# A change to a kernel

A Trainium2 kernel in raw Bass. Each change is traced through the code before it is run; then its result is given, and at the end why.

## The inputs

From the reference program:

~~~python
kernel_name = 'mk_lm_tower_d1_tok_ids256_r4_009238'
~~~

The reference program's inputs, by name, type and shape:

~~~text
x: int32 [8, 512]
L0_tok_base_embeddings: float32 [8000, 64]
L0_tok_rule_transform: float32 [100, 64, 64]
L0_tok_token_rules: int32 [8000]
L0_attn_Q: float32 [8, 32, 64]
L0_attn_K: float32 [8, 32, 64]
L0_attn_VO: float32 [8, 64, 64]
L0_ffn_Wg: float32 [64, 8]
L0_ffn_bg: float32 [8]
L0_ffn_bias: float32 [8]
L0_ffn_W1: float32 [8, 64, 128]
L0_ffn_b1: float32 [8, 128]
L0_ffn_W2: float32 [8, 128, 64]
L0_ffn_b2: float32 [8, 64]
~~~

## The kernel

This version passes the check below. Parts that the changes do not touch are left out, as marked.

~~~python
from contextlib import ExitStack
from itertools import chain
import numpy as np
import concourse.bass as bass
from concourse import mybir
COPIES = 8
def shape_constants():
    p = np.arange(128)
    eye = np.eye(128)
    before = (p[:, None] < p[None, :]).astype(np.float64)
    ramp = np.broadcast_to(p[None, :], (128, 128))
    cols = np.stack([p, p + 128], axis=1)
    c = np.arange(8)
    earlier = np.broadcast_to((c[None, :] < c[:, None]).reshape(1, 64), (128, 64))
    copy = (p % COPIES)[:, None]
    return np.concatenate([eye, before, ramp, cols, earlier, copy], axis=1).astype(np.float32)
def packed_weights(Q, K, VO, Wg, bg, gbias, W1, b1, W2, b2):
    H, R, D = Q.shape
    NE, _, HID = W1.shape
    half = [m.reshape(2, H // 2 * R, D) for m in (Q, K)]
    wqk = np.concatenate([h.transpose(2, 0, 1).reshape(D, -1) for h in half], axis=1)
    w1 = W1.transpose(1, 0, 2).reshape(D, -1)
# ... lines 23 to 33 left out
def lm_tower_kernel(nc, ids_in, table, rules, weights, consts, out, dims):
    F32, F32R, BF16, I32 = mybir.dt.float32, mybir.dt.float32r, mybir.dt.bfloat16, mybir.dt.int32
    ALU, ACT, AX = mybir.AluOpType, mybir.ActivationFunctionType, mybir.AxisListType
    B, T, VOCAB, D, NR, H, R, NE, HID = dims
    ROW = table.shape[1]
    J = T // 128
    NC = B * J
    QC = 8
    NQ = NC // QC
    TS = 64
    SHIFT = 6
    GT = 512 // TS
    FIRST = 2 * J
    SPAN = ((0, FIRST), (FIRST, NC))
    NG = [-(-(NR + ((hi - lo) * 128 - 1) // TS) // GT) for lo, hi in SPAN]
    BASE = (0, NG[0])
    TOTAL = NG[0] + NG[1]
    PAIRS = [[g] if g + 1 == end else [g, g + 1] for base, n in zip(BASE, NG) for end in (base + n,)
             for g in range(base, base + n, 2)]
    NP0 = -(-NG[0] // 2)
    XNR, XAR = 2, 3
    NE_IN = 8
    AHEAD = 3
    WARM = 10
    NPAIR = H // 2
    EPS = 1e-5
    SC = 1.0 / float(D) ** 0.5
    NSTAY = 2 * NPAIR * D + NPAIR * D + NE * D + NE + NE // 2 + 3 * NE
    NLOAD = 4 * 128 + NE * HID
    LEAD = 12
    ctx = ExitStack()
    with ctx:
        def sb(name, shape, dt=F32):
            return ctx.enter_context(nc.sbuf_tensor(name, shape, dt))
        def sem(name):
            return ctx.enter_context(nc.semaphore(name))
        bank = [ctx.enter_context(nc.psum_tensor(f"bank{i}", [128, 512], F32)) for i in range(8)]
        emb_sorted = [nc.dram_tensor(f"emb_sorted{i}", (NG[i] * 512, D), F32, kind="Internal").ap() for i in range(2)]
        y_sorted = [nc.dram_tensor(f"y_sorted{i}", (NG[i] * 512, D), F32, kind="Internal").ap() for i in range(2)]
        NPROB = 4
        cst = sb("cst", [128, 387 + QC * QC])
        ident, before_f, ramp_f, part_f = cst[:, 0:128], cst[:, 128:256], cst[:, 256:384], cst[:, 384:386]
        copy_f = cst[:, 386 + QC * QC:387 + QC * QC]
        earlier = cst[:, 386:386 + QC * QC].rearrange("p (c k) -> p c k", k=QC)
        before = sb("before", [128, 128], BF16)
# ... lines 79 to 125 left out
        trow = sb("trow", [1, 2, 128], I32)
# ... lines 127 to 129 left out
        with ExitStack() as part:
            front = part.enter_context(nc.sbuf_tensor("front", [128, 4 * H * 512], F32))
# ... lines 132 to 134 left out
            def tb(name, shape, dt=F32):
                return part.enter_context(nc.sbuf_tensor(name, shape, dt))
# ... lines 137 to 149 left out
        with ExitStack() as part:
            qs = part.enter_context(nc.sbuf_tensor("qs", [97, 2, H, 512], F32R))
            ks = part.enter_context(nc.sbuf_tensor("ks", [97, 2, H, 512], F32R))
            prob = part.enter_context(nc.sbuf_tensor("prob", [128, NPROB, 2, 512], F32))
        names = """scatters_issued xa_set xn2_ready stack_0 stack_1 stack_2 stack_3 cst_in ids_in
            rules_in w_in zero_set zeroed_0 zeroed_1 ids_ok oh_ok cons_ok rz_ok ranked pos_ok trule_ok trowed trow_ok
            scattered_0 scattered_1 eT_ps eT_ok y_ps y_ok xn_ready xa_ready w_h ones_ok w_ok xT_ps x_hi xs_ready
            xT2_ps x2_hi xs2_ready proj_ps qk_hi qk_lo ks_one s_ps mx_done mt_ps negm_ready m_in
# ... lines 158 to 160 left out
        S = {n: sem(n) for n in names}
# ... lines 162 to 165 left out
        RING = 2
        XT, PROJ, MT, RT, VO_STEPS = 4, (5, 6, 7, 8), (13, 5), 6, (9, 11, 13, 14)
        XT2, GATE, UP, DOWN, BACK = 7, 8, (9, 10, 11, 12, 13, 14, 15, 15), (12, 15, 15), (1, 2, 3, 4)
        def last_products(k):
            def down(b):
                return [("down", b, p) for p in range(NE // 2)]
            def back(b, tiles):
                return [("back", b, j) for j in tiles]
            def up(b, experts):
                return [("up", b, e) for e in experts]
            def vo(i):
                return [("vo", B - 1, i)]
            return {0: [("down", B - 3, 3), ("xT2", B - 2, 0)],
                    1: back(B - 3, (0, 1)) + [("gate", B - 2, 0)],
                    2: back(B - 3, (2, 3)) + [("rt", B - 1, 0)],
                    3: up(B - 2, (0,)) + vo(0) + up(B - 2, (1,)),
                    4: vo(1) + up(B - 2, (2, 3)),
                    5: vo(2) + up(B - 2, (4,)),
                    6: vo(3) + up(B - 2, (5,)),
                    7: up(B - 2, (6, 7)),
                    8: down(B - 2) + back(B - 2, (0, 1)),
                    9: back(B - 2, (2, 3)),
                    10: [("xT2", B - 1, 0), ("gate", B - 1, 0)],
                    11: up(B - 1, (0, 1)), 12: up(B - 1, (2, 3)), 13: up(B - 1, (4, 5)), 14: up(B - 1, (6, 7)),
                    15: down(B - 1) + back(B - 1, range(J))}[k]
        X_AT = {(0, XT), (1, 10), (2, 12)} | {(nb, XT) for nb in range(3, B)}
        R_AT = [(-1, 9 + g) for g in range(7)] + [(0, g // 2) for g in range(13)]
        def proj_at(nb):
            return {1: (11, 12, 13, 14), 2: (13, 14, 15, 15)}.get(nb, PROJ)
        def aux_at(b, k):
            todo = []
            if b == B:
                return last_products(k)
            if k == 0 and 0 <= b - 3 < B:
                todo.append(("down", b - 3, 3))
            if k == MT[1] and 0 <= b < B:
                todo.append(("mt", b, 1))
            if k in BACK and 0 <= b - 3 < B:
                todo.append(("back", b - 3, BACK.index(k)))
            if (b + 2, k) in X_AT:
                todo.append(("xT", b + 2, 0))
            todo += [("proj", b + 2, i) for i in range(4) if 0 <= b + 2 < B and proj_at(b + 2)[i] == k]
            if k == XT2 and 0 <= b - 2 < B:
                todo.append(("xT2", b - 2, 0))
            if k == RT and 0 <= b - 1 < B:
                todo.append(("rt", b - 1, 0))
            if k == GATE and 0 <= b - 2 < B:
                todo.append(("gate", b - 2, 0))
            if k == MT[0] and 0 <= b + 1 < B:
                todo.append(("mt", b + 1, 0))
            if k in VO_STEPS and 0 <= b - 1 < B:
                todo.append(("vo", b - 1, VO_STEPS.index(k)))
            if 0 <= b - 2 < B:
                todo += [("up", b - 2, e) for e in range(NE) if UP[e] == k]
                todo += [("down", b - 2, p) for p in range(3) if DOWN[p] == k]
            for g in range(TOTAL - BASE[1] + 1):
                if R_AT[g] == (b, k):
                    todo += [("rT", BASE[1] + g, 0)] if g < NG[1] else []
                    todo += [("rule", BASE[1] + g - 1, 0)] if g else []
            return todo
        order = [a for b in range(-2, B + 1) for k in range(16) for a in aux_at(b, k)]
        slot = {a: n for n, a in enumerate(order)}
        def ring(a):
            return bank[6 + slot[a] % RING]
        def drained(eng, a):
            n = slot[a] - RING
            if n < 0:
                return
            kind, b, i = order[n]
            if kind == "rT":
# ... lines 236 to 242 left out
            if kind == "vo":
                eng.wait_ge(S["vo_used"], J * b + i + 1)
            if kind == "xT":
                eng.wait_ge(S["xs_ready"], b + 1)
            if kind == "proj":
# ... lines 248 to 260 left out
        def folded(eng, a):
            if term[a] >= 2:
                kind, b, i = sums[term[a] - 2]
                eng.wait_ge(S["h1_ready" if kind == "vo" else "h2_ready"], J * b + i + 1)
        def s_units(b, k):
            nb, kk = divmod(16 * b + k + LEAD, 16)
            return [(nb, 2 * kk), (nb, 2 * kk + 1)] if 0 <= nb < B else []
        gate_exps = [(b + 2, 15) for b in range(B - 2)] + [(B, 5), (B, 14)]
        NST = 3
        es = [t.rearrange("(g p s) d -> p g (s d)", p=128, s=4) for t in emb_sorted]
        ys = [t.rearrange("(g h m s) d -> g m h (s d)", h=2, m=TS, s=4) for t in y_sorted]
        def load_pair(eng, n):
            i = n >= NP0
            g, at_ = PAIRS[n][0] - BASE[i], 2 * n % NE_IN
            w = len(PAIRS[n])
            eng.dma_start(e_in[:, at_:at_ + w, :], es[i][:, g:g + w, :]).then_inc(e_in_sem[i][n % (NE_IN // 2)], 16)
        def store_group(eng, g):
            i = g >= NG[0]
            eng.dma_start(ys[i][g - BASE[i]], y_out[:, g % 4, :].rearrange("m (h n) -> m h n", h=2)).then_inc(y_out_sem[i][g % 4], 16)
        def store_sent(eng, g):
            if g >= 0:
                i = g >= NG[0]
                eng.wait_ge(y_out_sem[i][g % 4], 16 * len(range(g, BASE[i] - 1, -4)))
        def loaded(g):
            n, r = next((n, p.index(g)) for n, p in enumerate(PAIRS) if g in p)
            return n, 2 * n % NE_IN + r
        block = ctx.enter_context(nc.Block())
        @block.sync
        def _(sp):
            sp.dma_start(ids[:, 0, :], ids_in).then_inc(S["ids_in"], 16)
            sp.dma_start(cst[:], consts).then_inc(S["cst_in"], 16)
            sp.dma_start(r_sb[0:D, :], rules).then_inc(S["rules_in"], 16)
            sp.wait_ge(e_got[0], 16 * QC)
            sp.dma_start(stay[:], weights[:, 0:NSTAY]).then_inc(S["w_in"], 16)
            sp.dma_start(load, weights[:, NSTAY:NSTAY + NLOAD]).then_inc(S["w_in"], 16)
            sp.wait_ge(S["scattered_0"], 16 * FIRST)
            for n in range(NP0 + AHEAD):
                if n < NP0:
# ... lines 299 to 309 left out
            def stack(b, g):
                if g == 0:
                    sp.wait_ge(S["qk_lo"], 4 * b + 4)
                if b >= 2:
                    sp.wait_ge(S["exp_done"], 32 * (b - 2) + 8 * (g + 1))
                for s, src in enumerate((qk_h, qk_l, qk_h)):
                    sp.dma_start(qs[32 * s:32 * s + 32, b % 2, 2 * g:2 * g + 2, :].bitcast(F32),
                                 src[32 * g:32 * g + 32, 0:2, :].bitcast(F32)).then_inc(S[f"stack_{g}"], 16)
                for s, src in enumerate((qk_h, qk_h, qk_l) if b else ()):
                    sp.dma_start(ks[32 * s:32 * s + 32, b % 2, 2 * g:2 * g + 2, :].bitcast(F32),
                                 src[32 * g:32 * g + 32, 2:4, :].bitcast(F32)).then_inc(S[f"stack_{g}"], 16)
            def max_row(b, half):
                sp.wait_ge(S["negm_ready"], 2 * b + half + 1)
                sp.dma_start(qs[96:97, b % 2, 4 * half:4 * half + 4, :].rearrange("o h (t n) -> o (h t) n", n=128).bitcast(F32),
                             negm[:, half, :].bitcast(F32)).then_inc(S["m_in"], 16)
                sp.wait_ge(S["m_in"], 32 * b + 16 * half + 16)
            for b in range(-2, B + 1):
# ... lines 327 to 344 left out
                if 0 <= b + 2 < B:
                    stack(b + 2, 2)
                for done in range(B - 3, B) if b == B else range(b - 3, b - 2) if b >= 3 else ():
                    sp.wait_ge(S["h2_ready"], J * (done + 1))
                    sp.dma_start(out[done].rearrange("(p j) d -> p j d", j=J),
# ... lines 350 to 352 left out
        def _(pool):
            pool.wait_ge(S["ids_ok"], 1)
            def fetch(chunks):
                for c in chunks:
                    nc.gpsimd.indirect_dma_start(etok[:, c, :], None, table,
                                                 bass.IndirectOffsetOnAxis(ap=ids[:, 1, c:c + 1], axis=0)).then_inc(e_got[c // QC], 16)
            def place(i, chunks):
                for c in chunks:
                    if c % QC == 0:
                        pool.wait_ge(S["pos_ok"], c // QC + 1)
                    nc.gpsimd.indirect_dma_start(emb_sorted[i], bass.IndirectOffsetOnAxis(ap=pos[:, c:c + 1], axis=0),
                                                 etok[:, c, 0:D], None).then_inc(S[f"scattered_{i}"], 16)
                    if c == 2:
                        nc.gpsimd.memset(mark[:], 0.0).then_inc(S["scatters_issued"], 1)
            def bring(i, b):
                for c in range(b * J, (b + 1) * J):
                    nc.gpsimd.indirect_dma_start(hbuf[:, c, :], None, y_sorted[i],
                                                 bass.IndirectOffsetOnAxis(ap=pos[:, c:c + 1], axis=0)).then_inc(y_loaded[b], 16)
            def values(b):
                pool.wait_ge(S["xn_ready"], b + 1)
                if b >= XAR:
                    pool.wait_ge(S["pv_done"], 16 * (b + 1 - XAR))
                nc.gpsimd.tensor_copy(xa[:, b % XAR, :, 1:D], xn[:, b % XNR, :, 0, 1:D]).then_inc(S["xa_ready"], 1)
            fetch(range(FIRST + 10))
            pool.wait_ge(S["zeroed_0"], 16 * 3)
            place(0, range(FIRST))
            fetch(range(FIRST + 10, NC))
            nc.gpsimd.memset(xa[:], 1.0).then_inc(S["xa_set"], 1)
            pool.wait_ge(S["xa_set"], 1)
            for g in range(NG[0] - 4, NG[0]):
                store_sent(pool, g)
            bring(0, 0)
            pool.wait_ge(S["zeroed_1"], 16 * 4)
            place(1, range(FIRST, FIRST + QC))
            bring(0, 1)
            values(0)
            place(1, range(FIRST + QC, NC))
            pool.wait_ge(S["scattered_1"], 16 * (NC - FIRST))
            for n in range(NP0, len(PAIRS) + AHEAD):
                if n < len(PAIRS):
                    if n >= NE_IN // 2:
                        pool.wait_ge(S["eT_ps"], PAIRS[n - NE_IN // 2][-1] + 1)
                    load_pair(pool, n)
                if n == NP0 + 1:
                    values(1)
                for g in PAIRS[n - AHEAD] if n >= NP0 + AHEAD else ():
                    pool.wait_ge(S["y_ok"], g + 1)
                    store_group(pool, g)
            for g in range(TOTAL - 4, TOTAL):
                store_sent(pool, g)
            for b in range(2, B):
                bring(1, b)
            n = 0
            def fold(a_, done, ready):
                nonlocal n
                _, b, i = a_
                c = J * b + i
                pool.wait_ge(S[done], c + 1)
                v, a = vtmp[:, term[a_] % 2, :], acc[:, term[a_] % 2, :]
                src = v
                width = 4 * D
# ... lines 414 to 422 left out
            for b in range(-2, B + 1):
                if 2 <= b + 2 < B:
                    values(b + 2)
                for k in range(16):
                    for a in aux_at(b, k):
# ... lines 428 to 432 left out
        def _(act):
            act.wait_ge(S["zero_set"], 1)
            for i, parts in enumerate((3, 4)):
                if i:
                    act.wait_ge(e_got[0], 16 * QC)
                flat = emb_sorted[i].rearrange("(z p s) d -> z p (s d)", z=parts, p=128)
                for z in range(parts):
# ... lines 440 to 453 left out
            for b in range(-2, B + 1):
                for k in range(16):
# ... lines 456 to 469 left out
                    if k % 4 == 3 and 0 <= b < B:
                        pair = k // 4
                        act.wait_ge(S["pv_done"], 16 * b + k + 1)
                        if b >= 2:
                            act.wait_ge(S["vo_ps"], J * (b - 1))
                            act.wait_ge(S["srow_in"], 32 * (b - 1))
                        nc.scalar.copy(ctxT[:, b % 2, pair, :], bank[5][:]).then_inc(S["ctx_copied"], 1)
                    for a in aux_at(b, k):
                        kind, ab, i = a
# ... lines 479 to 518 left out
                    if (b, k) in gate_exps:
                        act.wait_ge(S["gd_ready"], gate_exps.index((b, k)) + 1)
                        nc.scalar.activation(gs[:, 5, :], gs[:, 4, :], ACT.Exp).then_inc(S["ge_ready"], 1)
        @block.vector
        def _(dve):
            V = nc.vector
            linked = [0]
            def link(ins):
                linked[0] += 1
                ins.then_inc(S["dve_chain"], 1)
                dve.wait_ge(S["dve_chain"], linked[0])
            def wrap_clamp(f, tmp, size):
                link(V.tensor_scalar(tmp, f, 0.0, float(size), ALU.is_lt, ALU.mult))
                link(V.tensor_tensor(f, f, tmp, ALU.add))
                link(V.tensor_scalar(f, f, 0.0, float(size - 1), ALU.max, ALU.min))
# ... lines 534 to 547 left out
            def look(i, q):
                c0, c1 = q * QC, (q + 1) * QC
                lo = SPAN[i][0]
                rf, rt = rule[:, 0, c0:c1], rule[:, 1, c0:c1]
                dve.wait_ge(e_got[q], 16 * QC)
                link(V.tensor_copy(rf, etok[:, c0:c1, D].bitcast(I32)))
                wrap_clamp(rf, rt, NR)
                yield
                V.tensor_tensor(oh[:, c0 - lo:c1 - lo, :], ramp_f[:, 0:NR].unsqueeze(1).to_broadcast([128, QC, NR]),
                                rf.unsqueeze(2).to_broadcast([128, QC, NR]), ALU.is_equal).then_inc(S["oh_ok"], 1)
                dve.wait_ge(S["oh_ok"], q + 1)
                yield
                w = c1 - lo
                link(V.tensor_tensor(same[:, :, 0:w], rule[:, 0, lo:c1].unsqueeze(1).to_broadcast([128, QC, w]),
                                     rf.unsqueeze(2).to_broadcast([128, QC, w]), ALU.is_equal))
                link(V.tensor_tensor(same[:, :, w - QC:w], same[:, :, w - QC:w], earlier, ALU.mult))
                yield
                link(V.tensor_reduce(rank[:, c0:c1], same[:, :, 0:w], AX.X, ALU.add))
                link(V.tensor_copy(rule_i[:, c0:c1], rf))
            cum, tot = bank[4][:, 0:NR], bank[5][:, 0:NR]
            more, ends, first, key = (cnt[:, i, :] for i in range(4))
            def starts(i):
                dve.wait_ge(S["ranked"], i + 1)
                link(V.tensor_scalar(cnt_i[:, 0, :], tot, 1.0, -1.0, ALU.max, ALU.add))
                link(V.tensor_scalar(cnt_i[:, 1, :], cnt_i[:, 0, :], SHIFT, None, ALU.logical_shift_right))
                link(V.tensor_copy(more, cnt_i[:, 1, :]))
                link(V.tensor_tensor_scan(ends, more, zero_nr[:], 0.0, ALU.add, ALU.add))
                link(V.tensor_tensor(first, ends, more, ALU.subtract))
                link(V.scalar_tensor_tensor(key, first, float(B * T), cum, ALU.mult, ALU.add))
            def slots(i, q):
                c0, c1 = q * QC, (q + 1) * QC
                lo = SPAN[i][0]
                both, nth, ahead, at_in, past, gap, tile_, hi, mid, low, two = (slot_i[:, j, :] for j in range(11))
                link(V.tensor_tensor(sel[:], oh[:, c0 - lo:c1 - lo, :], key.unsqueeze(1).to_broadcast([128, QC, NR]), ALU.mult))
                link(V.tensor_reduce(slot_f[:], sel[:], AX.X, ALU.add))
                link(V.tensor_tensor(both, slot_f[:], rank[:, c0:c1], ALU.add))
                link(V.tensor_scalar(nth, both, SHIFT, (B * T >> SHIFT) - 1, ALU.logical_shift_right, ALU.bitwise_and))
                link(V.tensor_scalar(ahead, both, (B * T).bit_length() - 1, None, ALU.logical_shift_right))
                link(V.tensor_scalar(at_in, both, TS - 1, 2, ALU.bitwise_and, ALU.logical_shift_left))
                link(V.tensor_tensor(past, nth, ahead, ALU.add))
                link(V.scalar_tensor_tensor(gap, past, float(NR - 1), rule_i[:, c0:c1], ALU.add, ALU.subtract))
                link(V.scalar_tensor_tensor(past, nth, 1.0, gap, ALU.min, ALU.mult))
                link(V.tensor_tensor(tile_, past, rule_i[:, c0:c1], ALU.add))
                link(V.tensor_scalar(hi, tile_, 2, 8, ALU.logical_shift_right, ALU.logical_shift_left))
                link(V.tensor_scalar(low, tile_, 3, None, ALU.bitwise_and))
                link(V.tensor_tensor(two, hi, at_in, ALU.bitwise_or))
                V.tensor_tensor(pos[:, c0:c1], two, low, ALU.bitwise_or).then_inc(S["pos_ok"], 1)
                dve.wait_ge(S["pos_ok"], q + 1)
            def tile_rules(i):
                link(V.tensor_scalar(cnt[:, 4, :], ends, part_f[:, 0:1], None, ALU.is_le))
                link(V.tensor_reduce(trule[:], cnt[:, 4, :], AX.X, ALU.add))
                V.tensor_scalar(trule[:], trule[:], float(NR - 1), float(D), ALU.min, ALU.mult).then_inc(S["trule_ok"], 1)
                dve.wait_ge(S["trowed"], i + 1)
                V.tensor_copy(trow[:, i, :], bank[7][0:1, 0:128]).then_inc(S["trow_ok"], 1)
            def run(steps):
                for _ in steps:
                    pass
            run(look(0, 0))
            starts(0)
            slots(0, 0)
            tile_rules(0)
            run(look(1, 1))
            dve.wait_ge(S["w_h"], 3)
            V.tensor_tensor(wqk_l[:].rearrange("p o n -> p (o n)"), wqk_f,
                            wqk_h[:].rearrange("p o n -> p (o n)").bitcast(F32), ALU.subtract).then_inc(S["w_ok"], 1)
            V.tensor_tensor(w1_l[:], w1_f, w1_h[:].bitcast(F32), ALU.subtract).then_inc(S["w_ok"], 1)
            V.tensor_tensor(wg_l[:], wg_f, wg_h[:].bitcast(F32), ALU.subtract).then_inc(S["w_ok"], 1)
            for hh in range(2):
                r = slice(64 * hh, 64 * hh + 64)
                V.tensor_tensor(vo_blk[r, :, hh, :], vo_blk[r, :, hh, :], vo_row0[r, :, :], ALU.subtract).then_inc(S["w_ok"], 1)
            V.tensor_scalar(gi[:], ramp_f[:, 0:NE], 1000.0, None, ALU.add).then_inc(S["w_ok"], 1)
            later = chain(look(1, 2), look(1, 3))
            for g in range(NG[0]):
                dve.wait_ge(S["y_ps"], g + 1)
                store_sent(dve, g - 4)
                V.tensor_copy(y_out[:, g % 4, :], bank[2 + g % 2][0:TS, :]).then_inc(S["y_ok"], 1)
                if g >= 6:
                    next(later, None)
            run(later)
            starts(1)
            slots(1, 1)
            tile_rules(1)
            def layernorm(b, done):
                if done == "xn_ready":
                    dve.wait_ge(y_loaded[b], 16 * J)
                else:
                    dve.wait_ge(S["h1_ready"], J * (b + 1))
                h4 = hbuf[:, b * J:(b + 1) * J, :]
                wide = [128, J, D]
                s_ = [ln_s[:, i, :] for i in range(8)]
                link(V.tensor_reduce(s_[0], h4, AX.X, ALU.add))
                link(V.tensor_scalar(s_[1], s_[0], 1.0 / D, None, ALU.mult))
                yield
                link(V.tensor_tensor(ln_c[:], h4, s_[1].unsqueeze(2).to_broadcast(wide), ALU.subtract))
                yield
                link(V.tensor_tensor(ln_q[:], ln_c[:], ln_c[:], ALU.mult))
                yield
                link(V.tensor_reduce(s_[2], ln_q[:], AX.X, ALU.add))
                link(V.tensor_scalar(s_[3], s_[2], 1.0 / D, EPS, ALU.mult, ALU.add))
                link(V.tensor_scalar(s_[4].bitcast(I32), s_[3].bitcast(I32), 1, None, ALU.logical_shift_right))
                yield
                link(V.tensor_scalar(s_[5].bitcast(I32), s_[4].bitcast(I32), -1.0, float(0x5F3759DF), ALU.mult, ALU.add))
                for i in range(3):
                    if i == 1:
                        yield
                    link(V.scalar_tensor_tensor(s_[6], s_[5], -0.5, s_[5], ALU.mult, ALU.mult))
                    link(V.tensor_tensor(s_[7], s_[6], s_[3], ALU.mult))
                    link(V.scalar_tensor_tensor(s_[5], s_[7], 1.5, s_[5], ALU.add, ALU.mult))
                yield
                if done == "xn_ready" and b >= XNR:
                    dve.wait_ge(S["xT_ps"], b + 1 - XNR)
                    dve.wait_ge(S["xa_ready"], b + 1 - XNR)
                if done == "xn2_ready" and b >= 1:
                    dve.wait_ge(S["xT2_ps"], b)
                V.tensor_tensor(xn[:, b % XNR] if done == "xn_ready" else xn2[:], ln_c[:].unsqueeze(2).to_broadcast([128, J, 2, D]),
                                s_[5].unsqueeze(2).unsqueeze(3).to_broadcast([128, J, 2, D]), ALU.mult).then_inc(S[done], 1)
            def gate(b, logits):
# ... lines 665 to 670 left out
                def over_e(v):
                    return v.unsqueeze(2).to_broadcast(w3)
                V.tensor_tensor(l, logits[:, 0:J * NE].rearrange("p (j e) -> p j e", e=NE),
                                bg_f[:, 0, :].unsqueeze(1).to_broadcast(w3), ALU.add).then_inc(S["gate_used"], 1)
# ... lines 675 to 677 left out
                def pick(l_, m_, i_, oh_):
                    link(V.tensor_reduce(m_, l_, AX.X, ALU.max))
                    link(V.tensor_tensor(eq, l_, over_e(m_), ALU.is_equal))
                    yield
                    link(V.scalar_tensor_tensor(cand, eq, -1000.0, gi3, ALU.mult, ALU.add))
                    link(V.tensor_reduce(i_, cand, AX.X, ALU.min))
                    link(V.tensor_tensor(oh_, ramp3, over_e(i_), ALU.is_equal))
# ... lines 685 to 687 left out
                yield from pick(l2, m2, i2, oh2)
                V.tensor_tensor(dd, m2, m1, ALU.subtract).then_inc(S["gd_ready"], 1)
                yield
                dve.wait_ge(S["ge_ready"], b + 1)
                link(V.tensor_scalar(w2_, ee, 1.0, None, ALU.add))
                link(V.reciprocal(w1_, w2_))
                link(V.tensor_tensor(w2_, ee, w1_, ALU.mult))
                link(V.tensor_tensor(t1, oh1, over_e(w1_), ALU.mult))
                link(V.tensor_tensor(t2, oh2, over_e(w2_), ALU.mult))
                link(V.tensor_tensor(comb[:], t1, t2, ALU.add))
            gating = iter(())
            norms = []
            N_AT = {1: (-1, 3), 2: (0, 8), 3: (0, 12)}
            for b in range(-2, B + 1):
                if b == -2:
                    run(layernorm(0, "xn_ready"))
                for k in range(16):
                    if (b, k) == (-2, 9):
                        slots(1, 2)
                        slots(1, 3)
                    if k == 0 and 0 <= b - 2 < B - 2:
                        norms.append(layernorm(b - 2, "xn2_ready"))
                    norms += [layernorm(nb, "xn_ready") for nb in range(1, B) if N_AT.get(nb, (nb - 3, 8)) == (b, k)]
                    for _ in range(2 if b == 0 else 1):
                        while norms and next(norms[0], norms) is norms:
                            norms.pop(0)
                    if (b, k) in ((B - 1, 15), (B, 9)):
                        for _ in layernorm(B - 2 if b < B else B - 1, "xn2_ready"):
                            pass
                    if k == 0 or k in ((9, 10, 11, 12) if b < B else (2, 3, 4, 5, 7, 11, 12, 13, 14, 15)):
                        next(gating, None)
                    for nb, u in s_units(b, k):
                        n = 32 * nb + u
                        dve.wait_ge(S["s_ps"], n + 1)
                        if nb >= 1 and u % 16 == 0:
                            dve.wait_ge(S["mt_ps"], 2 * nb - 1 + u // 16)
                        V.tensor_reduce(mx[:, u // 16, u % 16:u % 16 + 1], bank[3 + n % 2][:], AX.X, ALU.max).then_inc(S["mx_done"], 1)
                    for a in aux_at(b, k):
                        kind, ab, i = a
                        if kind == "xT":
                            dve.wait_ge(S["x_hi"], ab + 1)
                            lo_rows = xs[64:128, 0, :]
# ... lines 730 to 737 left out
                        if kind == "back":
                            dve.wait_ge(S["bk_ps"], J * ab + i + 1)
                            folded(dve, a)
                            V.tensor_tensor(vtmp[:, term[a] % 2, :].rearrange("p (e d) -> p e d", d=D),
                                            ring(a)[:].rearrange("p (e d) -> p e d", d=D),
                                            comb[:, i, :].unsqueeze(2).to_broadcast([128, NE, D]), ALU.mult).then_inc(S["bk_used"], 1)
                        if kind == "proj":
                            dve.wait_ge(S["qk_hi"], 4 * ab + i + 1)
                            V.tensor_tensor(qk_l[:, i, :], ring(a)[:], qk_h[:, i, :].bitcast(F32), ALU.subtract).then_inc(S["qk_lo"], 1)
# ... lines 747 to 752 left out
                            n = J * ab + i
                            dve.wait_ge(S["vo_ps"], n + 1)
                            dve.wait_ge(S["rsum_ready"], ab + 1)
                            folded(dve, a)
                            V.tensor_tensor(vtmp[:, term[a] % 2, :].rearrange("p (q t e) -> p t q e", t=2, e=D),
                                            ring(a)[:].rearrange("p (q t e) -> p t q e", t=2, e=D),
                                            rsum[:, i, :, :].unsqueeze(3).to_broadcast([128, 2, NPAIR, D]),
                                            ALU.mult).then_inc(S["vo_used"], 1)
        @block.tensor
        def _(pe):
            M = nc.tensor.matmul
            pe.wait_ge(S["cons_ok"], 2)
            def count(i):
                lo, hi = SPAN[i]
                for c in range(lo, hi):
                    if c % QC == 0:
                        pe.wait_ge(S["oh_ok"], c // QC + 1)
                    M(bank[4][:, 0:NR], before[:], oh[:, c - lo, :], start=c == lo, stop=c == hi - 1)
                    last = M(bank[5][:, 0:NR], ones_bf[:], oh[:, c - lo, :], start=c == lo, stop=c == hi - 1)
                last.then_inc(S["ranked"], 1)
                pe.wait_ge(S["trule_ok"], i + 1)
                M(bank[7][0:1, 0:128], trule[:], ident, start=True, stop=True).then_inc(S["trowed"], 1)
                pe.wait_ge(S["trow_ok"], i + 1)
            tile_at = {}
            def columns(g):
                i = g >= NG[0]
                t = (g - BASE[i]) * GT
                n = max(0, t + GT - max(t, NR))
                tile_at[g] = [s * D for s in range(t, t + GT - n)]
                if n:
                    first = t + GT - n - NR
                    tile_at[g] += nc.values_load_multi_w_load_instructions(
                        trow[0:1, i, first:first + n], engines=[mybir.EngineType.PE], min_val=0, max_val=(NR - 1) * D,
                        skip_runtime_bounds_check_because="clamped above")[1]
            def turn(g, out_):
                n, at_ = loaded(g)
                i = n >= NP0
                pe.wait_ge(e_in_sem[i][n % (NE_IN // 2)], 16 * len(range(n, (0, NP0)[i] - 1, -NE_IN // 2)))
                for i in range(2):
                    last = nc.tensor.transpose(out_[:, i * 128:(i + 1) * 128], e_in[:, at_, 2 * i * D:2 * (i + 1) * D], ident)
                last.then_inc(S["eT_ps"], 1)
            def apply(g, out_):
                pe.wait_ge(S["eT_ok"], g + 1)
                for s in range(GT):
                    col = s % 2 * 256 + s % 4 // 2 * 128 + s // 4 * TS
                    at_ = tile_at[g][s]
                    last = M(out_[0:TS, s * D:(s + 1) * D], eT[:, g % 2, col:col + TS],
                             r_sb[:, at_:at_ + D] if isinstance(at_, int) else r_sb[:, bass.ds(at_, D)],
                             start=True, stop=True)
                last.then_inc(S["y_ps"], 1)
            count(0)
            pe.wait_ge(S["rules_in"], 16)
            pe.wait_ge(S["rz_ok"], 2)
            pe.wait_ge(S["scatters_issued"], 1)
            for _ in range(WARM):
                M(bank[5][:, 0:384], ident, cst[:, 0:384], start=True, stop=True)
            for g in range(NG[0] + 1):
                if g < NG[0]:
                    columns(g)
                    if g >= 2:
                        pe.wait_ge(S["eT_ok"], g - 1)
                    turn(g, bank[g % 2])
                if g >= 1:
                    if g >= 3:
                        pe.wait_ge(S["y_ok"], g - 2)
                    apply(g - 1, bank[2 + (g - 1) % 2])
            count(1)
            pe.wait_ge(S["y_ok"], NG[0])
            pe.wait_ge(S["w_ok"], 6)
            def aux(a):
                kind, b, i = a
                out_ = ring(a)
                if kind == "xT":
                    pe.wait_ge(S["xn_ready"], b + 1)
                if kind == "xT2":
                    pe.wait_ge(S["xn2_ready"], b + 1)
                drained(pe, a)
                if kind == "rT":
                    columns(b)
                    turn(b, out_)
                if kind == "rule":
                    apply(b, out_)
                if kind in ("xT", "xT2"):
                    for j in range(J):
                        tile_ = xn[:, b % XNR, j] if kind == "xT" else xn2[:, j]
                        last = nc.tensor.transpose(out_[:, j * 128:(j + 1) * 128], tile_.rearrange("p t d -> p (t d)"), ident)
                    last.then_inc(S[kind + "_ps"], 1)
                if kind == "proj":
                    pe.wait_ge(S["xs_ready"], b + 1)
                    M(out_[:], wqk_h[:, i, :], xs[:, 0, :], start=True, stop=False)
                    M(out_[:], wqk_l[:, i, :], xs[:, 0, :], start=False, stop=True).then_inc(S["proj_ps"], 1)
                if kind == "gate":
                    pe.wait_ge(S["xs2_ready"], b + 1)
                    for j in range(J):
                        o = out_[:, j * NE:(j + 1) * NE]
                        M(o, xs[:, 1, j * 128:(j + 1) * 128], wg_h[:], start=True, stop=False)
                        last = M(o, xs[:, 1, j * 128:(j + 1) * 128], wg_l[:], start=False, stop=True)
                    last.then_inc(S["gate_ps"], 1)
                if kind == "up":
                    M(out_[:], w1_h[:, i * HID:(i + 1) * HID], xs[:, 1, :], start=True, stop=False)
                    M(out_[:], w1_l[:, i * HID:(i + 1) * HID], xs[:, 1, :], start=False, stop=True).then_inc(S["up_ps"], 1)
                if kind == "down":
                    pe.wait_ge(S["relu_done"], NE * b + 2 * i + 2)
                    for t in range(2):
                        last = M(out_[64 * t:64 * t + 64, :], w2_f[:, 2 * i + t, :], hid[:, 2 * i + t, :], start=True, stop=True)
                    last.then_inc(S["dn_ps"], 1)
                if kind == "back":
                    pe.wait_ge(S["dn_ok"], NE // 2 * (b + 1))
                    for p in range(NE // 2):
                        last = nc.tensor.transpose(out_[:, p * 128:(p + 1) * 128], hid[:, 2 * p, i * 128:(i + 1) * 128], ident)
                    last.then_inc(S["bk_ps"], 1)
                if kind == "mt":
                    pe.wait_ge(S["mx_done"], 32 * b + 16 * (i + 1))
                    nc.tensor.transpose(out_[0:4 * J, 0:128], mx[:, i, :], ident).then_inc(S["mt_ps"], 1)
                if kind == "rt":
                    pe.wait_ge(S["srow_in"], 32 * (b + 1))
                    for j in range(J):
                        last = nc.tensor.transpose(out_[:, j * 8:(j + 1) * 8], srow[:, j * 128:(j + 1) * 128], ident[0:8, 0:8])
                    last.then_inc(S["rt_ps"], 1)
                if kind == "vo":
                    pe.wait_ge(S["ctx_copied"], NPAIR * (b + 1))
                    for pair in range(NPAIR):
                        last = M(out_[:, pair * 128:(pair + 1) * 128], ctxT[:, b % 2, pair, i * 128:(i + 1) * 128],
                                 vo_blk[:, pair, :, :].rearrange("p t e -> p (t e)"), start=True, stop=True)
                    last.then_inc(S["vo_ps"], 1)
            for b in range(-2, B + 1):
                for k in range(16):
                    step = 16 * b + k + 1
                    for u in (2 * step, 2 * step + 1):
                        if 0 <= u < 32 * B:
                            ub, pair, ut, hh = u // 32, u // 8 % 4, u // 2 % 4, u % 2
                            h = 2 * pair + hh
                            pe.wait_ge(S["m_in"], 32 * ub + 16 * (h // 4 + 1))
                            if u >= NST:
                                pe.wait_ge(S["exp_done"], u - NST + 1)
                            M(bank[u % NST][:], ks[:, ub % 2, h, ut * 128:(ut + 1) * 128], qs[:, ub % 2, h, :],
                              start=True, stop=True).then_inc(S["st_ps"], 1)
                    todo = list(s_units(b, k))
                    def score_tile():
                        if not todo:
                            return
                        nb, u = todo.pop(0)
                        n = 32 * nb + u
                        h, tt = u // J, u % J
                        pe.wait_ge(S[f"stack_{h // 2}"], 96 * (nb + 1))
                        if n >= 2:
                            pe.wait_ge(S["mx_done"], n - 1)
                        M(bank[3 + n % 2][:], qs[0:96, nb % 2, h, tt * 128:(tt + 1) * 128], ks[0:96, nb % 2, h, :],
                          start=True, stop=True).then_inc(S["s_ps"], 1)
                    score_tile()
                    if 0 <= b < B:
                        pair, ut = k // 4, k % 4
                        pe.wait_ge(S["exp_done"], 32 * b + 2 * k + 2)
                        pe.wait_ge(S["xa_ready"], b + 1)
                        if ut == 0 and NPAIR * b + pair >= 1:
                            pe.wait_ge(S["ctx_copied"], NPAIR * b + pair)
                        for hh in range(2):
                            last = M(bank[5][64 * hh:64 * hh + 64, :], xa[:, b % XAR, ut, :],
                                     prob[:, (16 * b + k) % NPROB, hh, :], start=(ut == 0), stop=(ut == J - 1))
                        last.then_inc(S["pv_done"], 1)
                    score_tile()
                    for a in aux_at(b, k):
                        aux(a)
                    score_tile()
INPUTS = ['x', 'L0_tok_base_embeddings', 'L0_tok_rule_transform', 'L0_tok_token_rules', 'L0_attn_Q', 'L0_attn_K',
          'L0_attn_VO', 'L0_ffn_Wg', 'L0_ffn_bg', 'L0_ffn_bias', 'L0_ffn_W1', 'L0_ffn_b1', 'L0_ffn_W2', 'L0_ffn_b2']
def kernel(**inputs):
# ... lines 920 to 935 left out
    args = [nc.dram_tensor(name, a.shape, mybir.dt.from_np(a.dtype), kind="ExternalInput").ap() for name, a in arrays.items()]
    out = nc.dram_tensor("out", (batch, seq, width), mybir.dt.float32, kind="ExternalOutput").ap()
    heads, rank = weights[0].shape[0:2]
    experts, _, hidden = weights[5 + 1].shape
    lm_tower_kernel(nc, *args, out, (batch, seq, vocab, width, rules.shape[0], heads, rank, experts, hidden))
    return run_bass_kernel_spmd(nc, [arrays], core_ids=[0]).results[0]["out"]
~~~

## The check

Each version is built for the chip and then run in the instruction-level simulator with its race detector on. The run must end, and the outputs must be finite and agree with the reference within bounds. A version can fail by a data race, a semaphore race, a deadlock, NaN or inf, wrong values, a read of memory that it has not written, or a refusal by the build. The simulator fills memory that was never written with NaN and refuses most reads of bytes that still belong to an earlier tile.

## Change 1, to the kernel above

~~~diff
--- before.py
+++ after.py
@@ -188,10 +188,12 @@
                     10: [("xT2", B - 1, 0), ("gate", B - 1, 0)],
                     11: up(B - 1, (0, 1)), 12: up(B - 1, (2, 3)), 13: up(B - 1, (4, 5)), 14: up(B - 1, (6, 7)),
                     15: down(B - 1) + back(B - 1, range(J))}[k]
-        X_AT = {(0, XT), (1, 10), (2, 12)} | {(nb, XT) for nb in range(3, B)}
-        R_AT = [(-1, 9 + g) for g in range(7)] + [(0, g // 2) for g in range(13)]
+        R_AT = [(-1, 13)] * 20
+        def x_at(nb):
+            return {1: (0, 2), 2: (0, 13)}.get(nb, (nb - 2, XT))
         def proj_at(nb):
-            return {1: (11, 12, 13, 14), 2: (13, 14, 15, 15)}.get(nb, PROJ)
+            return {1: ((0, 2), (0, 2), (0, 3), (0, 3)), 2: ((0, 14), (0, 14), (0, 15), (0, 15))}.get(
+                nb, [(nb - 2, k) for k in PROJ])
         def aux_at(b, k):
             todo = []
             if b == B:
@@ -202,9 +204,8 @@
                 todo.append(("mt", b, 1))
             if k in BACK and 0 <= b - 3 < B:
                 todo.append(("back", b - 3, BACK.index(k)))
-            if (b + 2, k) in X_AT:
-                todo.append(("xT", b + 2, 0))
-            todo += [("proj", b + 2, i) for i in range(4) if 0 <= b + 2 < B and proj_at(b + 2)[i] == k]
+            todo += [("xT", nb, 0) for nb in range(B) if x_at(nb) == (b, k)]
+            todo += [("proj", nb, i) for nb in range(B) for i in range(4) if proj_at(nb)[i] == (b, k)]
             if k == XT2 and 0 <= b - 2 < B:
                 todo.append(("xT2", b - 2, 0))
             if k == RT and 0 <= b - 1 < B:
@@ -383,21 +384,22 @@
                 store_sent(pool, g)
             bring(0, 0)
             pool.wait_ge(S["zeroed_1"], 16 * 4)
-            place(1, range(FIRST, FIRST + QC))
-            bring(0, 1)
+            place(1, range(FIRST, FIRST + 2 * QC))
             values(0)
-            place(1, range(FIRST + QC, NC))
+            place(1, range(FIRST + 2 * QC, NC))
             pool.wait_ge(S["scattered_1"], 16 * (NC - FIRST))
             for n in range(NP0, len(PAIRS) + AHEAD):
                 if n < len(PAIRS):
                     if n >= NE_IN // 2:
                         pool.wait_ge(S["eT_ps"], PAIRS[n - NE_IN // 2][-1] + 1)
                     load_pair(pool, n)
-                if n == NP0 + 1:
-                    values(1)
+                if n == NP0 + 2:
+                    bring(0, 1)
                 for g in PAIRS[n - AHEAD] if n >= NP0 + AHEAD else ():
                     pool.wait_ge(S["y_ok"], g + 1)
                     store_group(pool, g)
+                if n == NP0 + 6:
+                    values(1)
             for g in range(TOTAL - 4, TOTAL):
                 store_sent(pool, g)
             for b in range(2, B):
@@ -598,7 +600,7 @@
                 link(V.tensor_reduce(trule[:], cnt[:, 4, :], AX.X, ALU.add))
                 V.tensor_scalar(trule[:], trule[:], float(NR - 1), float(D), ALU.min, ALU.mult).then_inc(S["trule_ok"], 1)
                 dve.wait_ge(S["trowed"], i + 1)
-                V.tensor_copy(trow[:, i, :], bank[7][0:1, 0:128]).then_inc(S["trow_ok"], 1)
+                V.tensor_copy(trow[:, i, :], bank[5][0:1, 0:128]).then_inc(S["trow_ok"], 1)
             def run(steps):
                 for _ in steps:
                     pass
@@ -621,12 +623,12 @@
                 dve.wait_ge(S["y_ps"], g + 1)
                 store_sent(dve, g - 4)
                 V.tensor_copy(y_out[:, g % 4, :], bank[2 + g % 2][0:TS, :]).then_inc(S["y_ok"], 1)
-                if g >= 6:
+                if 5 <= g < 9 or g >= 11:
                     next(later, None)
             run(later)
             starts(1)
             slots(1, 1)
-            tile_rules(1)
+            slots(1, 2)
             def layernorm(b, done):
                 if done == "xn_ready":
                     dve.wait_ge(y_loaded[b], 16 * J)
@@ -697,18 +699,18 @@
                 link(V.tensor_tensor(comb[:], t1, t2, ALU.add))
             gating = iter(())
             norms = []
-            N_AT = {1: (-1, 3), 2: (0, 8), 3: (0, 12)}
+            N_AT = {1: (0, 0), 2: (0, 10), 3: (0, 14)}
             for b in range(-2, B + 1):
                 if b == -2:
                     run(layernorm(0, "xn_ready"))
                 for k in range(16):
                     if (b, k) == (-2, 9):
-                        slots(1, 2)
                         slots(1, 3)
+                        tile_rules(1)
                     if k == 0 and 0 <= b - 2 < B - 2:
                         norms.append(layernorm(b - 2, "xn2_ready"))
                     norms += [layernorm(nb, "xn_ready") for nb in range(1, B) if N_AT.get(nb, (nb - 3, 8)) == (b, k)]
-                    for _ in range(2 if b == 0 else 1):
+                    for _ in range((4 if k < 3 else 2) if b == 0 else 1):
                         while norms and next(norms[0], norms) is norms:
                             norms.pop(0)
                     if (b, k) in ((B - 1, 15), (B, 9)):
@@ -762,17 +764,19 @@
         def _(pe):
             M = nc.tensor.matmul
             pe.wait_ge(S["cons_ok"], 2)
-            def count(i):
+            def count(i, q):
                 lo, hi = SPAN[i]
-                for c in range(lo, hi):
-                    if c % QC == 0:
-                        pe.wait_ge(S["oh_ok"], c // QC + 1)
+                pe.wait_ge(S["oh_ok"], q + 1)
+                if i:
+                    pe.wait_ge(S["trow_ok"], i)
+                for c in range(q * QC, (q + 1) * QC):
                     M(bank[4][:, 0:NR], before[:], oh[:, c - lo, :], start=c == lo, stop=c == hi - 1)
                     last = M(bank[5][:, 0:NR], ones_bf[:], oh[:, c - lo, :], start=c == lo, stop=c == hi - 1)
-                last.then_inc(S["ranked"], 1)
+                if c == hi - 1:
+                    last.then_inc(S["ranked"], 1)
+            def rule_row(i):
                 pe.wait_ge(S["trule_ok"], i + 1)
-                M(bank[7][0:1, 0:128], trule[:], ident, start=True, stop=True).then_inc(S["trowed"], 1)
-                pe.wait_ge(S["trow_ok"], i + 1)
+                M(bank[5][0:1, 0:128], trule[:], ident, start=True, stop=True).then_inc(S["trowed"], 1)
             tile_at = {}
             def columns(g):
                 i = g >= NG[0]
@@ -780,6 +784,7 @@
                 n = max(0, t + GT - max(t, NR))
                 tile_at[g] = [s * D for s in range(t, t + GT - n)]
                 if n:
+                    pe.wait_ge(S["trow_ok"], i + 1)
                     first = t + GT - n - NR
                     tile_at[g] += nc.values_load_multi_w_load_instructions(
                         trow[0:1, i, first:first + n], engines=[mybir.EngineType.PE], min_val=0, max_val=(NR - 1) * D,
@@ -800,7 +805,8 @@
                              r_sb[:, at_:at_ + D] if isinstance(at_, int) else r_sb[:, bass.ds(at_, D)],
                              start=True, stop=True)
                 last.then_inc(S["y_ps"], 1)
-            count(0)
+            count(0, 0)
+            rule_row(0)
             pe.wait_ge(S["rules_in"], 16)
             pe.wait_ge(S["rz_ok"], 2)
             pe.wait_ge(S["scatters_issued"], 1)
@@ -816,7 +822,8 @@
                     if g >= 3:
                         pe.wait_ge(S["y_ok"], g - 2)
                     apply(g - 1, bank[2 + (g - 1) % 2])
-            count(1)
+                if g in (8, 11, 13):
+                    count(1, (8, 11, 13).index(g) + 1)
             pe.wait_ge(S["y_ok"], NG[0])
             pe.wait_ge(S["w_ok"], 6)
             def aux(a):
@@ -887,6 +894,8 @@
                                 pe.wait_ge(S["exp_done"], u - NST + 1)
                             M(bank[u % NST][:], ks[:, ub % 2, h, ut * 128:(ut + 1) * 128], qs[:, ub % 2, h, :],
                               start=True, stop=True).then_inc(S["st_ps"], 1)
+                    if (b, k) == (-2, 9):
+                        rule_row(1)
                     todo = list(s_units(b, k))
                     def score_tile():
                         if not todo:
@@ -904,6 +913,7 @@
                         pair, ut = k // 4, k % 4
                         pe.wait_ge(S["exp_done"], 32 * b + 2 * k + 2)
                         pe.wait_ge(S["xa_ready"], b + 1)
+                        pe.wait_ge(S["trow_ok"], 2)
                         if ut == 0 and NPAIR * b + pair >= 1:
                             pe.wait_ge(S["ctx_copied"], NPAIR * b + pair)
                         for hh in range(2):
~~~

### Trace

1. Hunks in order.
 - R_AT becomes `[(-1, 13)] * 20`. `x_at` and `proj_at` place xT and proj of chunks 1 and 2 at b = 0. Touches ring banks 6 and 7 through `order` and `slot`.
 - `aux_at` now looks up (b, k) in those maps.
 - Pool: two blocks of `place(1, ..)` come before `values(0)`. `bring(0, 1)` moves to n == NP0+2 and `values(1)` to n == NP0+6. Touches hbuf, xa, y_loaded[1], xa_ready.
 - `tile_rules` reads bank[5] row 0 instead of bank[7].
 - DVE: `later` is stepped at g 5..8 and from 11. `slots(1, 2)` comes earlier; `tile_rules(1)` moves to (-2, 9).
 - N_AT[1] becomes (0, 0), N_AT[2] (0, 10), N_AT[3] (0, 14), with more steps per k at b = 0.
 - PE: `count` is split by q, with `rule_row` separate and writing bank[5]. `columns` waits trow_ok, count(1, q) runs at g 8, 11, 13, rule_row(1) at (-2, 9), and a trow_ok wait stands before the pv matmuls.

2. Sizes. `ut = k // ..` style indices and `stop=(ut == J - 1)` with `ut = k % 4` give J = 4. `slots(1, 3)` with QC = 8 gives NC = 32, so B = 8 and FIRST = 8. GT = 8. `R_AT[g]` is indexed up to NG[1] and has 20 entries, so NG[1] <= 19. `ranked` for span 1 comes only from the count at g = 13, so NG[0] >= 14. NG[0] = ceil((NR+15)/8) >= 14 gives NR >= 90, and NG[1] = ceil((NR+47)/8) is 18 or 19. Taking 15 and 19: NP0 = 8, TOTAL = 34, pairs 8..17 are (15,16), (17,18), .., (27,28) = pair 14, (29,30) = pair 15, (31,32), (33).

3. Split counts. Does count(1, 3) at PE g = 13 have its one-hots? `look` does its oh_ok increment after its first yield. Steps: g = 5 reaches look(1,2)'s first yield, g = 6 issues oh_ok 3, g = 7 its last yield, g = 8 enters look(1,3), g = 11 issues oh_ok 4. DVE at g = 11 needs y_ps 12, issued by PE at g = 12. PE then waits oh_ok 4 at g = 13. For count(1, 2) at g = 11, oh_ok 3 needs y_ps 7, also earlier. Closed by those counts.

4. Banks 4 and 5 during the split. The group is open from g = 8 to 13. The turn and apply products use banks 0..3, and WARM's writes to bank 5 precede g = 0. The count also waits `trow_ok` 1, so the DVE read of bank 5 row 0 is over. `starts(1)` reads tot after ranked 2. rule_row(1) waits trule_ok 2, incremented by DVE after `starts(1)`, whose reads are linked. The pv matmuls wait trow_ok 2. No unordered access to bank 5 is found.

5. Pool before the load loop. `place(1, range(8, 24))` waits pos_ok 2 and 3; DVE issues slots(1,1) and slots(1,2) before layernorm(0). `values(0)` then gets xn_ready 1. The block at c = 24 waits pos_ok 4, from DVE at (-2, 9), reached after xT and proj of chunk 0, which need no pool scatter of span 1. This part proceeds.

6. Layout of the rule work. All of rT 15..33 and rule 15..33 now sit at (-1, 13): `aux_at(-1, 13)` yields mt(0, 0), then rT(15), rT(16), rule(15), .., rT(33), rule(32), rule(33). PE executes the whole list before it leaves step (-1, 13).

7. Pool load loop, by hand.
 - n = 8: loads pair 8. It waits eT_ps for pair 4's last group, already done.
 - n = 10: loads pair 10, then `bring(0, 1)`; span 0 stores were waited for earlier by `store_sent(pool, g)`.
 - n = 11: loads pair 11, waits y_ok 16 and 17, stores groups 15 and 16.
 - n = 12: waits eT_ps 17, loads pair 12, stores 17 and 18.
 - n = 13: loads pair 13, stores 19 and 20.
 - n = 14: waits eT_ps 21, loads pair 14, stores 21 and 22, then `if n == NP0 + 6: values(1)`.
 `values(1)` begins with `pool.wait_ge(S["xn_ready"], 2)`. Pair 15 is loaded only at n = 15, behind this wait on the same queue.

8. Who raises xn_ready to 2? DVE's layernorm(1), appended at N_AT[1] = (0, 0), after DVE has passed (-1, 13), (-1, 14) and (-1, 15). Can DVE get there while PE is still inside (-1, 13)? At (-1, 14), s_units gives 16*(-1)+14+12 = 10, so nb = 0 and u = 20, 21. DVE runs `dve.wait_ge(S["s_ps"], n + 1)`, i.e. 21. PE issues score tiles 20 and 21 in its own (-1, 14); its step (-1, 13) issues only 18 and 19, and no tile of a later step. DVE therefore needs PE out of (-1, 13).

9. Can PE leave (-1, 13) while pool stands in values(1)? At rT(29), `turn` has n = 15 and waits e_in_sem[1][3] >= 16 * len(range(15, 7, -4)) = 32. Pair 11 gave 16; the other 16 are pair 15's. The sync engine issues only `n < NP0`, as its partly visible loop shows, and the pool's loop runs from NP0. Pair 15 is not yet issued. PE waits on pool, pool on DVE's xn_ready, DVE on PE's s_ps: a cycle.

10. Could the left-out code or another size open it? Lines of `drained` and the y_out drain are not printed, but they can only add waits (group 27's y_out slot also needs group 23's store, which is behind values(1) too). With NG = 14 and 18, NP0 = 7, values(1) comes at n = 13 and pair 14, groups 28 and 29, is still missing while PE must turn up to 31. The cycle stays. In the earlier version xn_ready 2 came from the layernorm(1) appended at (-1, 3), whose steps need nothing of the rule work, so that wait was harmless.

11. Remaining places. Chunk 1's xT and proj at (0, 2) and (0, 3) come after layernorm(1)'s accelerated steps at (0, 0) and (0, 1), but execution does not get that far.

12. Forecast: the cycle from steps 7 to 9 holds on every schedule, since each member is an in-order queue blocked on a semaphore whose increment is behind another member's wait. No earlier race was found. The run is expected to stop in a deadlock around group 29.

Verdict before the run: it deadlocks (chance of passing: 3 in 100).

### Result

The version failed with a data race.

~~~text
PsumBankConflict: PSUM bank conflict (core 0): PE WRITE(bank5) and the earlier DVE READ(bank5) both use PSUM bank 5, partitions 0-31, and nothing orders them: the earlier instruction is DVE instruction #46 and engine PE is only synchronized with DVE instructions through #45.
Prior Instruction I-3035 : DVE TensorCopy wait:S[trowed]>=1 out=[dt.int32@trow_set:[[256, 1], [1, 128]]] in=[dt.float32@bank5_set:[[512, 1], [1, 128]]]  update:S[trow_ok]++1
Current Instruction I-5060 :  PE Matmult wait:S[scatters_issued]>=1 out=[dt.float32@bank5_set:[[512, 128], [1, 384]]] in=[dt.float32@cst_set:[[451, 128], [1, 384]], dt.float32@cst_set:[[451, 128], [1, 128]]] start_tensor_calc=True stop_tensor_calc=True tile_size=(128, 128) tile_position=(0, 0) 
~~~

## Trying a fix

The message pairs DVE's `TensorCopy` of bank 5 row 0 (instruction #46, `trow_ok` increment) with PE's 384-column WARM matmul. PE knows DVE only through #45. The change moved the rule row from bank 7 to bank 5 and dropped the `trow_ok` wait after that product. Step 4 orders WARM before g = 0, but not after DVE's read; the wait in `count(1, 1)` comes later. PE needs `trow_ok` 1 before WARM; waiting there leaves the rest of the split intact. Counts for span 1 and the pv matmuls already have such waits. The patch also cures the cycle of steps 7 to 9, which this abort hid: pair 15's load must not stand behind `values(1)`. Its condition moves to the loop's last iteration, after all loads and stores are issued.

~~~diff
--- before.py
+++ after.py
@@ -399,5 +399,5 @@
                     pool.wait_ge(S["y_ok"], g + 1)
                     store_group(pool, g)
-                if n == NP0 + 6:
+                if n == len(PAIRS) + AHEAD - 1:
                     values(1)
             for g in range(TOTAL - 4, TOTAL):
@@ -811,4 +811,5 @@
             pe.wait_ge(S["rz_ok"], 2)
             pe.wait_ge(S["scatters_issued"], 1)
+            pe.wait_ge(S["trow_ok"], 1)
             for _ in range(WARM):
                 M(bank[5][:, 0:384], ident, cst[:, 0:384], start=True, stop=True)
~~~

DVE's copy needs only `trowed` 1, already issued, so the new PE wait closes the bank 5 conflict without a cycle. PE can finish all rule groups at (-1, 13) before pool waits for `xn_ready` 2. DVE then reaches layernorm(1) at (0, 0), and `xa_ready` 2 arrives before layernorm(3) and chunk 1 need it. The remaining risk is left-out sync or ACT code ordered for the old projection steps; passing is likely. Chance of passing: 80 in 100.

The patched version passed the check.

The pass confirms that both hunks together satisfy the check; neither ran alone, and the patched version was not run on a chip. By the code, the second hunk, the `trow_ok` wait, cures the bank 5 fault and orders the warm-up after DVE's copy. The first lets pair 15 load before `values(1)`, which now comes after all loads and stores of the loop are issued. The `trow_ok` wait could also stand at the end of `rule_row`.

## Why change 1 failed

The deciding rule is in the message and in the Trainium skill's PSUM page: engines must be kept apart by bank and quadrant. In the passing kernel the copy read bank 7, and the dropped `trow_ok` wait also stood before the warm-up. The warm-up also writes the bytes that the copy reads. On a chip the two could collide, or the warm-up could overwrite the rule row before the copy reads it, and the result could be wrong (not run).

For the cycle, the rule is that no load which PE needs may stand, in pool's order, behind a wait whose increment needs PE past that load.

The trace in hindsight. Step 4 closed bank 5 by pairing the copy with `count(1, q)`; the warm-up was never paired with `tile_rules(0)`, so its "No unordered access to bank 5 is found" is false. Step 1 had recorded the copy's move to bank 5 but not the removed wait. Step 12's "No earlier race was found" rests on that gap, and its forecast of a deadlock as the first stop was wrong. Step 2 is also off by one: the loop is `for g in range(NG[0] + 1)`, so the count at g = 13 needs only NG[0] >= 13; this does not open the cycle.

The deadlock of steps 7 to 9 recounts correctly on the printed lines. That SP loads no pair from `NP0` on is read from a loop of which lines 299 to 309 are left out. It lies later than the reported conflict, and no run reached it: the patched version removes it together with the conflict.

To carry over. When a change moves a PSUM read to another bank or drops the wait after it, pair that read with every access by another engine to the same bank and quadrant, warm-up matmuls included, and name the wait that orders each pair.
